# A change to a kernel

A Trainium2 kernel in raw Bass for eight cores. Each change is traced through the code before it is run; then its result is given, and at the end why.

## The inputs

The reference program's inputs, by name, type and shape, before any split over the cores:

~~~text
L0_attn_a_x: float32 [8, 2048, 1024]
L0_attn_a_Wq: float32 [1024, 1024]
L0_attn_a_Wk: float32 [1024, 1024]
L0_attn_a_Wv: float32 [1024, 1024]
L0_attn_b_norm1_w: float32 [1024]
L0_attn_b_Wq: float32 [1024, 1024]
L0_attn_b_Wk: float32 [1024, 1024]
L0_attn_b_Wv: float32 [1024, 1024]
L0_attn_b_beta_w: float32 [1024, 1]
L0_attn_b_beta_b: float32 [1]
L0_attn_b_Wo: float32 [1024, 1024]
L0_attn_b_alpha_logit: float32 [1024]
L0_attn_b_norm2_w: float32 [1024]
L0_attn_b_w_gate: float32 [1024, 2048]
L0_attn_b_w_up: float32 [1024, 2048]
L0_attn_b_w_down: float32 [2048, 1024]
L0_ffn_w_router: float32 [1024]
L0_ffn_W1: float32 [1024, 4096]
L0_ffn_b1: float32 [4096]
L0_ffn_W2: float32 [4096, 1024]
L0_ffn_b2: float32 [1024]
~~~

## The kernel

This version passes the check below. Parts that the changes do not touch are left out, as marked.

~~~python
import numpy as np
import ml_dtypes
from contextlib import ExitStack
import concourse.bass as bass
import concourse.mybir as mybir
from concourse.bass_utils import run_bass_kernel_spmd
F32 = mybir.dt.float32
BF16 = mybir.dt.bfloat16
I32 = mybir.dt.int32
AF = mybir.ActivationFunctionType
ALU = mybir.AluOpType
AX = mybir.AxisListType.X
BF = ml_dtypes.bfloat16
P = 128
B = 8
T = 2048
D = 1024
# ... lines 18 to 22 left out
ND = D // P
# ... lines 24 to 30 left out
def build_consts():
    c = {}
    c['ident16'] = np.eye(P, dtype=np.float32).astype(BF)
    c['ident32'] = np.eye(P, dtype=np.float32)
    c['ones32'] = np.ones((P, P), dtype=np.float32)
    jj = np.arange(P)[:, None]
    ii = np.arange(P)[None, :]
    c['mask_jle'] = (jj <= ii).astype(np.float32).astype(BF)
    c['mask_gt'] = (jj > ii).astype(np.float32).astype(BF)
    c['mask_jlt'] = (jj < ii).astype(np.float32).astype(BF)
    c['ones16'] = np.ones((P, 1), dtype=np.float32).astype(BF)
    tok = np.arange(P)[:, None] + P * np.arange(NT)[None, :]
    c['nlater'] = (T - 1 - tok).astype(np.float32)
    c['tokbig'] = (2 * T + tok).astype(np.float32)
    c['lane16'] = np.tile(np.arange(P, dtype=np.float32), (P, 1)).astype(BF)
    perm = np.zeros((P, 32), dtype=np.float32)
    perm[:, 0:8] = np.arange(8)
    perm[:, 8:15] = P * np.arange(1, 8)
# ... lines 49 to 55 stand in the diff
    c['mean_scale'] = np.tile(np.array(mean_scale, dtype=np.float32), (P, 1))
    return c
SIGNALS = [
    [('a_wv0', 16), ('ab_xrl0', 64), ('ab_m_dmm', 64)],
    [('ab_m_lst', 3)],
# ... lines 61 to 95 left out
    [('a_xadd1', 64), ('ab_wo_ld', 16), ('ab_wg1', 16)],
    [('a_xadd2', 48), ('ab_wq_ld', 16), ('ab_wu1', 16)],
    [('a_xadd3', 48)],
    [('a_xlast', 32)],
    [('a_xsum', 2)],
# ... lines 101 to 110 stand in the diff
    [('ab_uev1', 16)],
    [('ab_omm', 16)],
    [('ab_oev', 16)],
    [('ab_xl', 16)],
    [('ab_xin0', 32)],
# ... lines 116 to 172 left out
    [('ab_xst1', 16)],
    [('ab_xst2', 16)],
    [('ab_xst3', 16)],
    [('zrow', 16)],
    [('v0_ldw1', 64), ('v1_ldw1', 64)],
# ... lines 178 to 184 stand in the diff
class Mem:
    def __init__(self, nc, es):
        self.nc = nc
        self.es = es
    def sb(self, name, shape, dtype):
        return self.es.enter_context(self.nc.sbuf_tensor(name, list(shape), dtype))
    def ps(self, name, shape, dtype=F32):
        return self.es.enter_context(self.nc.psum_tensor(name, list(shape), dtype))
def build_nc():
# ... lines 194 to 196 left out
    wD = {}
    for nm, shape in [('aWq', [D, D]), ('aWk', [D, D]), ('aWv', [D, D]), ('f_router', [1, D]), ('fW1', [D, FF]), ('fb1', [P, FF // P]), ('fW2', [FF, D]), ('fb2', [1, D]), ('b_n1', [P, D // P]), ('bWq', [D, D]), ('bWk', [D, D]), ('bWv', [D, D]), ('b_betaw', [P, D // P]), ('b_betab', [1, 1]), ('bWo', [D, D]), ('b_alpha', [P, D // P]), ('b_n2', [P, D // P]), ('b_gate', [D, HID]), ('b_up', [D, HID]), ('b_down', [HID, D])]:
        wD[nm] = nc.dram_tensor(nm, shape, F32, kind='ExternalInput').ap()
    cD = {}
    for nm, arr in consts.items():
        dt = BF16 if arr.dtype == BF else F32
        cD[nm] = nc.dram_tensor('c_' + nm, list(arr.shape), dt, kind='ExternalInput').ap()
# ... lines 204 to 209 left out
    with es:
        b = Mem(nc, es)
        emit(b, consts, cD, wD, x_all, out, sel_dram, upd_dram, y_dram)
    return nc
def emit(b, consts, cD, wD, x_all, out, sel_dram, upd_dram, y_dram):
# ... lines 215 to 223 left out
    def sem(name):
        return handles[name]
    def at(name, count):
        return bases[name] + count
# ... lines 228 to 233 left out
    cS = {}
    for nm, arr in consts.items():
        dt = BF16 if arr.dtype == BF else F32
        cS[nm] = b.sb('cs_' + nm, arr.shape, dt)
# ... lines 238 to 263 left out
    def at_kib(name, shape, dtype, kib):
        return nc.alloc_sbuf_tensor_at(name, list(shape), dtype, offset=arena + int(kib * 1024))
# ... lines 266 to 273 left out
    r_bcs = [at_kib('r_bc', (P, D), F32, 120), at_kib('r_bc1', (P, D), F32, 130.25)]
# ... lines 275 to 294 left out
    def center_router(v, r_bc):
        v.tensor_reduce(out=m_red[:, 0:1], in_=r_bc[:, :], axis=AX, op=ALU.add)
        v.drain()
        v.tensor_scalar(out=m_red[:, 0:1], in0=m_red[:, 0:1], scalar1=-1.0 / D, scalar2=None, op0=ALU.mult)
        v.drain()
        v.tensor_scalar(out=r_bc[:, :], in0=r_bc[:, :], scalar1=m_red[:, 0:1], scalar2=None, op0=ALU.add)
        v.drain()
    def router_dot_tile(v, inv, tt, i):
        v.scalar_tensor_tensor(out=dot_scrs[inv][i % 2], in0=x_tok[:, tt * D:(tt + 1) * D], scalar=1.0, in1=r_bcs[inv][:, :],
                               op0=ALU.mult, op1=ALU.mult, accum_out=m_dot[:, tt:tt + 1])
        if i % 2 == 1:
            v.drain()
    def emit_attn_a():
# ... lines 308 to 349 left out
        def attn_a_sync(s):
            s.dma_start(out=upd_dram.ap()[0:1, :], in_=cD['zrow']).then_inc(sem('zrow'), 16)
            for h in range(4):
                s.dma_start(out=wv32[:, 2 * h * D:2 * (h + 1) * D].rearrange('p (k n) -> p k n', k=2),
                            in_=wD['aWv'].rearrange('(k p) n -> p k n', p=P)[:, 2 * h:2 * h + 2, :]).then_inc(sem(f'a_wv{h}'), 16)
# ... lines 355 to 373 left out
        def attn_a_gpsimd(g):
# ... lines 375 to 377 left out
            for nm in consts:
                g.dma_start(out=cS[nm][:, :], in_=cD[nm]).then_inc(sem('ld_c'), 16)
            g.wait_ge(sem('a_wvmm'), at('a_wvmm', 1))
            g.dma_start(out=wq16[:, :].rearrange('p (k n) -> p k n', k=ND),
                        in_=wD['aWq'].rearrange('(k p) n -> p k n', p=P)).then_inc(sem('a_wq'), 16)
            for gi in range(NGRP):
                g.wait_ge(sem('a_coef'), at('a_coef', gi + 1))
                for j in range(4):
# ... lines 386 to 390 left out
                    g.tensor_scalar(out=diag_of(n), in0=cS['ident32'][:, :], scalar1=coef[:, n:n + 1], scalar2=1.0,
                                    op0=ALU.mult, op1=ALU.mult).then_inc(sem('a_diag'), 1)
                if gi == NGRP - 2:
                    g.wait_ge(sem('a_ymm'), at('a_ymm', ymm_no(4 * (NT - 2) + 3)))
                    g.wait_ge(sem('a_z'), at('a_z', NT - 1))
                    g.dma_start(out=wk16[:, :].rearrange('p (k n) -> p k n', k=ND),
                                in_=wD['aWk'].rearrange('(k p) n -> p k n', p=P)).then_inc(sem('a_wk'), 16)
            g.wait_ge(sem('a_ytr'), at('a_ytr', NT))
            g.dma_start(out=r_bcs[0][:, :], in_=wD['f_router'][0, :].partition_broadcast(P)).then_inc(sem('v0_ldr'), 16)
            g.dma_start(out=b2_bcs[0][:, :], in_=wD['fb2'][0, :].partition_broadcast(P)).then_inc(sem('v0_ldb2'), 16)
            g.dma_start(out=fb1_s[:, :], in_=wD['fb1']).then_inc(sem('ld_fb1'), 16)
            for i in range(NT - 2):
# ... lines 403 to 407 left out
                g.dma_start(out=x_tok[:, tt * D:(tt + 1) * D], in_=x_all[0, tt * P:(tt + 1) * P, :],
                            accum_op=ALU.add).then_inc(sem(f'a_xadd{i % 4}'), 16)
# ... lines 410 to 412 left out
            g.dma_start(out=mod_buf[0]['w1'][:, :].rearrange('p (k n) -> p k n', k=ND),
                        in_=wD['fW1'].rearrange('(k p) n -> p k n', p=P)[:, :, 0:D]).then_inc(sem('v0_ldw1'), 16)
        @blk.scalar
        def attn_a_scalar(s):
# ... lines 417 to 441 left out
            def z_scale(tt):
# ... lines 443 to 446 left out
                s.activation(out=z_of(tt), in_=x_tile(n), func=AF.Identity, scale=coef[:, n:n + 1]).then_inc(sem('a_z'), 1)
# ... lines 448 to 489 left out
        def attn_a_tensor(t):
            t.wait_ge(sem('ld_c'), at('ld_c', total('ld_c')))
# ... lines 492 to 568 left out
        def attn_a_vector(v):
# ... lines 570 to 591 left out
            def coefs(gi):
# ... lines 593 to 601 left out
                v.tensor_tensor(out=coef[:, c0:c0 + 4], in0=dotw[:, c0:c0 + 4], in1=inv8[:, c0:c0 + 4],
                                op=ALU.mult).then_inc(sem('a_coef'), 1)
# ... lines 604 to 630 left out
            v.wait_ge(sem('ld_c'), at('ld_c', total('ld_c')))
# ... lines 632 to 664 left out
            for c in range(ND):
                sc = s_fm[:, (c % 2) * T:(c % 2 + 1) * T]
                v.wait_ge(sem('a_mmm'), at('a_mmm', c + 1))
                v.tensor_tensor_scan(out=sc[:, 1:T], data0=decay[:, 1:T], data1=mps[c % 2][:, 1:T], initial=0.0,
                                     op0=ALU.mult, op1=ALU.add).then_inc(sem('a_scan'), 1)
# ... lines 670 to 672 left out
                for side in range(2):
                    tt = c + side * (NT // 2)
                    v.tensor_tensor(out=x_tok[:, tt * D:(tt + 1) * D], in0=x_tok[:, tt * D:(tt + 1) * D],
                                    in1=sc[:, side::2], op=ALU.mult).then_inc(sem('a_prod'), 1)
# ... lines 677 to 681 left out
            for side in range(2):
                tt = ND - 1 + side * (NT // 2)
                v.tensor_tensor(out=x_tok[:, tt * D:(tt + 1) * D], in0=x_tok[:, tt * D:(tt + 1) * D],
                                in1=x_last[:, side * D:(side + 1) * D], op=ALU.add).then_inc(sem('a_xsum'), 1)
# ... lines 686 to 737 left out
    def norm_scales(v, g):
# ... lines 739 to 744 left out
        v.scalar_tensor_tensor(out=bsc[:, 4 * g:4 * g + 4], in0=mean4, scalar=-1.0, in1=ab_sq8[:, 8 * g + 4:8 * g + 8],
                               op0=ALU.mult, op1=ALU.mult).then_inc(sem('ab_asc'), 1)
    def emit_mod(inv):
        V = f'v{inv}_'
# ... lines 749 to 777 left out
        def mod_gpsimd(g):
# ... lines 779 to 785 left out
            if inv == 0:
                g.dma_start(out=w2[:, :].rearrange('p (k n) -> p k n', k=ND),
                            in_=wD['fW2'].rearrange('(k p) n -> p k n', p=P)[:, 0:ND, :]).then_inc(sem(V + 'ldw2'), 16)
            for q in range(1, NQ4):
                g.wait_ge(sem(V + 'h1mm'), at(V + 'h1mm', up0[q]))
                g.dma_start(out=w1[:, :].rearrange('p (k n) -> p k n', k=ND),
                            in_=wD['fW1'].rearrange('(k p) n -> p k n', p=P)[:, :, q * D:(q + 1) * D]).then_inc(sem(V + 'ldw1'), 16)
                g.wait_ge(sem(V + 'h2mm'), at(V + 'h2mm', 16 * q))
                g.dma_start(out=w2[:, :].rearrange('p (k n) -> p k n', k=ND),
                            in_=wD['fW2'].rearrange('(k p) n -> p k n', p=P)[:, q * ND:(q + 1) * ND, :]).then_inc(sem(V + 'ldw2'), 16)
                if inv == 0 and q == 1:
                    g.dma_start(out=bwk[:, :].rearrange('p (k n) -> p k n', k=ND), in_=wD['bWk'].rearrange('(k p) n -> p k n', p=P)).then_inc(sem('ab_wk_ld'), 16)
                    g.dma_start(out=n1w, in_=wD['b_n1']).then_inc(sem('ab_vecs'), 16)
                    g.dma_start(out=n2w, in_=wD['b_n2']).then_inc(sem('ab_vecs'), 16)
                    g.dma_start(out=alph, in_=wD['b_alpha']).then_inc(sem('ab_vecs'), 16)
                    g.dma_start(out=btw, in_=wD['b_betaw']).then_inc(sem('ab_vecs'), 16)
                    g.dma_start(out=swv_tmp[0:1, 0:1], in_=wD['b_betab']).then_inc(sem('ab_vecs'), 16)
                if inv == 0 and q == 2:
                    g.wait_ge(sem(V + 'h2ev'), at(V + 'h2ev', 16))
                    g.dma_start(out=bwv[:, :].rearrange('p (k n) -> p k n', k=ND), in_=wD['bWv'].rearrange('(k p) n -> p k n', p=P)).then_inc(sem('ab_wv_ld'), 16)
            if inv == 0:
                g.wait_ge(sem('zrow'), at('zrow', 16))
                g.wait_ge(sem(V + 'gidx'), at(V + 'gidx', 1))
                for tt in range(NT):
# ... lines 810 to 814 left out
                    g.indirect_dma_start(out=x_tok[:, tt * D:(tt + 1) * D], out_offset=None, in_=upd_dram.ap()[0:1 + P * min(tt + 1, 8), :],
                                         in_offset=bass.IndirectOffsetOnAxis(idx_add[:, tt:tt + 1], axis=0), bounds_check=bcz_reg,
                                         oob_is_err=True, compute_op=ALU.add).then_inc(sem(f'ab_xin{tt // 2}'), 16)
            else:
                g.wait_ge(sem(V + 'xst'), at(V + 'xst', 64))
                for rt in range(8):
                    g.wait_ge(sem(V + 'h2ev'), at(V + 'h2ev', 48 + 2 * rt + 2))
                    g.indirect_dma_start(out=out, out_offset=bass.IndirectOffsetOnAxis(idx_sel[:, rt:rt + 1], axis=0),
                                         in_=acc[:, rt * D:(rt + 1) * D], in_offset=None, bounds_check=bc2_reg, oob_is_err=True,
                                         compute_op=ALU.add).then_inc(sem(V + 'sadd'), 16)
# ... lines 825 to 847 left out
        def mod_vector(v):
# ... lines 849 to 858 left out
            v.tensor_tensor(out=m_score[:, :], in0=m_dot[:, :], in1=st['rstd'][:, :], op=ALU.mult).then_inc(sem(V + 'score'), 1)
            v.scalar_tensor_tensor(out=st['nmr'][:, :], in0=ag2[:, 0::2], scalar=mean_f, in1=st['rstd'][:, :], op0=ALU.mult, op1=ALU.mult)
            v.tensor_scalar(out=st['rstd1'][:, :], in0=st['rstd'][:, :], scalar1=1.0, scalar2=None, op0=ALU.add).then_inc(sem(V + 'nmr'), 1)
            v.drain()
            v.memset(rk[:, 0:256], 0.0)
            def score_diag(g):
                v.tensor_tensor(out=sdg[:, g * 512:(g + 1) * 512].rearrange('p (q t) -> p q t', q=4),
                                in0=cS['ident32'][:, :].unsqueeze(1).to_broadcast([P, 4, P]),
                                in1=m_score[:, 4 * g:4 * g + 4].unsqueeze(2).to_broadcast([P, 4, P]), op=ALU.mult).then_inc(sem(V + 'sdiag'), 1)
# ... lines 868 to 879 left out
            def rank_finish():
# ... lines 881 to 889 left out
                v.tensor_tensor_scan(out=m_cum[:, 1:NT], data0=cS['ones32'][:, 0:NT - 1], data1=m_flag[:, 0:NT - 1],
                                     initial=0.0, op0=ALU.mult, op1=ALU.add).then_inc(sem(V + 'flag'), 1)
                v.scalar_tensor_tensor(out=m_nb[:, :], in0=m_flag[:, :], scalar=0.0, in1=cS['tokbig'][:, :], op0=ALU.is_equal, op1=ALU.mult)
            def token_rows():
# ... lines 894 to 915 left out
                if inv == 0:
                    v.scalar_tensor_tensor(out=idx_add[:, :], in0=pos[:, 0:NT], scalar=1.0, in1=m_flag[:, :],
                                           op0=ALU.add, op1=ALU.mult).then_inc(sem(V + 'gidx'), 1)
# ... lines 919 to 936 left out
            for m in range(64):
# ... lines 938 to 943 left out
                if q == 0:
                    v.tensor_tensor(out=a_, in0=h2ps[m % 4][:, :], in1=b2_bc[:, h * 512:(h + 1) * 512],
                                    op=ALU.add).then_inc(sem(V + 'h2ev'), 1)
                else:
                    if q == 1 and h == 0:
                        v.wait_ge(sem(V + 'scl'), at(V + 'scl', rt + 1))
                    v.scalar_tensor_tensor(out=a_, in0=h2ps[m % 4][:, :], scalar=w_sel[:, rt:rt + 1], in1=a_,
                                           op0=ALU.mult, op1=ALU.add).then_inc(sem(V + 'h2ev'), 1)
# ... lines 952 to 954 left out
        def mod_scalar(s):
# ... lines 956 to 964 left out
            for tt in range(NT):
                s.activation(out=x_tok[:, tt * D:(tt + 1) * D], in_=x_tok[:, tt * D:(tt + 1) * D], func=AF.Identity,
                             scale=st['rstd1'][:, tt:tt + 1], bias=st['nmr'][:, tt:tt + 1]).then_inc(sem(V + 'xln'), 1)
            s.wait_ge(sem('ld_fb1'), at('ld_fb1', 16))
            for q, u, ft, r0, w in ((q, u, *unit) for q in range(NQ4) for u, unit in enumerate(ups[q])):
# ... lines 970 to 975 left out
                if q == 1 and u >= 8:
                    rt = u - 8
                    s.wait_ge(sem(V + 'h2ev'), at(V + 'h2ev', 2 * rt + 2))
                    s.activation(out=acc[:, rt * D:(rt + 1) * D], in_=acc[:, rt * D:(rt + 1) * D], func=AF.Identity,
                                 scale=w_sel[:, rt:rt + 1]).then_inc(sem(V + 'scl'), 1)
        @blk.tensor
        def mod_tensor(t):
# ... lines 983 to 986 left out
            def score_rows(g):
                t.wait_ge(sem(V + 'sdiag'), at(V + 'sdiag', 4 - g))
                t.matmul(bc[:, g * 512:(g + 1) * 512], lhsT=cS['ones32'][:, :], rhs=sdg[:, g * 512:(g + 1) * 512],
                         start=True, stop=True).then_inc(sem(V + 'bc'), 1)
            score_rows(3)
            for J in range(NT - 1, -1, -1):
# ... lines 993 to 996 left out
                for I in range(J, NT):
                    ii = t.matmul(rk[:, J * 16 + I:J * 16 + I + 1], lhsT=cmp_[:, c0 + (I - J) * P:c0 + (I - J + 1) * P],
                                  rhs=cS['ones16'][:, :], start=True, stop=True)
                ii.then_inc(sem(V + 'rks'), 1)
            t.wait_ge(sem(V + 'flag'), at(V + 'flag', 1))
            t.matmul(pos[:, 0:NT], lhsT=cS['mask_jlt'][:, :], rhs=m_flag[:, :], start=True, stop=False)
            t.matmul(pos[:, 0:NT], lhsT=cS['ones32'][:, :], rhs=m_cum[:, :], start=False, stop=True).then_inc(sem(V + 'pos'), 1)
# ... lines 1004 to 1009 left out
            def sel_transpose(c):
# ... lines 1011 to 1013 left out
                for dt in range(ND):
                    ii = t.transpose(out=selps[c % 2][:, dt * P:(dt + 1) * P], in_=sel_tok[:, c * SELW + dt * P:c * SELW + (dt + 1) * P],
                                     identity=cS['ident16'][:, :])
# ... lines 1017 to 1051 left out
    def m_group_sums(v, lo, hi):
# ... lines 1053 to 1056 left out
        v.tensor_tensor(out=ab_ms[:, lo:hi], in0=ag2[:, 2 * lo:2 * hi:2], in1=ag2[:, 2 * lo:2 * hi:2], op=ALU.mult)
        v.drain()
        v.scalar_tensor_tensor(out=ab_ms[:, lo:hi], in0=ag2[:, 2 * lo + 1:2 * hi:2], scalar=1e-06, in1=ab_ms[:, lo:hi],
                               op0=ALU.add, op1=ALU.add)
# ... lines 1061 to 1066 left out
    def m_normalize(s, tt):
        if tt >= 2:
            s.wait_ge(sem('ab_m_htr'), at('ab_m_htr', tt - 1))
        s.activation(out=m_rot[tt % 2][:, :], in_=x_tok[:, tt * D:(tt + 1) * D], func=AF.Identity,
                     scale=ab_rstd[:, tt:tt + 1]).then_inc(sem('ab_m_hem'), 1)
    def m_transpose(t, tt):
# ... lines 1073 to 1075 left out
        for dt in range(ND):
            ii = t.transpose(out=mtr[tt % 2][:, dt * P:(dt + 1) * P], in_=m_rot[tt % 2][:, dt * P:(dt + 1) * P],
                             identity=cS['ident16'][:, :])
        ii.then_inc(sem('ab_m_htr'), 1)
    def m_evict(v, tt):
        v.wait_ge(sem('ab_m_htr'), at('ab_m_htr', tt + 1))
        sb, tl = divmod(tt, 4)
        v.tensor_tensor(out=xfm16[:, sb * 4096:(sb + 1) * 4096].rearrange('p (dt t) -> p dt t', dt=ND)[:, :, tl * P:(tl + 1) * P],
                        in0=mtr[tt % 2][:, :].rearrange('p (dt t) -> p dt t', dt=ND),
                        in1=n2w.unsqueeze(2).to_broadcast([P, ND, P]), op=ALU.mult).then_inc(sem('ab_m_hev'), 1)
    def emit_attnb():
        V = 'ab_'
        NSB = 4
        SROWS = NT // 2
        v_fm = at_kib('v_fm', (P, ND * T), BF16, 0)
        q_fm = at_kib('q_fm', (P, ND * T), BF16, 0)
        u_tok = at_kib('u_tok', (P, NT * D), BF16, 98)
# ... lines 1093 to 1121 left out
        def w_ps(i, h):
            return bank[2 * (i % 2) + h]
# ... lines 1124 to 1127 left out
        def first_of(i):
            return i // SROWS * SROWS
# ... lines 1130 to 1141 left out
        def tiles_of(I):
            lst = []
            for j in range(first_of(4 * I), 4 * I + 4):
                if j < 4 * I + 3:
                    lst.append(('g', I, j))
                lst.append(('q', I, j))
            return lst
        def row_tiles(i):
            I, il = divmod(i, 4)
            if I + 1 >= NSB:
                return []
            lst = tiles_of(I + 1)
# ... lines 1154 to 1162 stand in the diff
        order = tiles_of(0) + [x for i in range(NT) for x in row_tiles(i)]
        place = {x: sum(side_of(*y) == side_of(*x) for y in order[:n]) for n, x in enumerate(order)}
        def tile_no(kind, I, j):
            return place[kind, I, j]
        M_TILES = {12: ((), (0, 1)), 13: ((2, 3), (4, 5)), 14: ((6, 7), (8, 9)), 15: ((10, 11), (12, 13))}
# ... lines 1168 to 1170 left out
        def attn_b_gpsimd(g):
            g.wait_ge(sem(V + 'hem'), at(V + 'hem', 4))
            g.wait_ge(sem(V + 'xst0'), at(V + 'xst0', 16))
            g.dma_start(out=bwo.rearrange('p (k n) -> p k n', k=ND), in_=wD['bWo'].rearrange('(k p) n -> p k n', p=P)).then_inc(sem(V + 'wo_ld'), 16)
            g.wait_ge(sem(V + 'hem'), at(V + 'hem', 8))
            g.wait_ge(sem(V + 'xst1'), at(V + 'xst1', 16))
            g.dma_start(out=bwq.rearrange('p (k n) -> p k n', k=ND), in_=wD['bWq'].rearrange('(k p) n -> p k n', p=P)).then_inc(sem(V + 'wq_ld'), 16)
# ... lines 1178 to 1197 left out
        def attn_b_vector(v):
            def h_evict(tt):
                v.wait_ge(sem(V + 'htr'), at(V + 'htr', tt + 1))
                sb, tl = divmod(tt, 4)
                v.tensor_tensor(out=h_fm[:, sb * 4096:(sb + 1) * 4096].rearrange('p (dt t) -> p dt t', dt=ND)[:, :, tl * P:(tl + 1) * P],
                                in0=htr[tt % 2][:, :].rearrange('p (dt t) -> p dt t', dt=ND),
                                in1=n1w.unsqueeze(2).to_broadcast([P, ND, P]), op=ALU.mult).then_inc(sem(V + 'hev'), 1)
# ... lines 1205 to 1235 left out
            v.tensor_scalar(out=ab_eb[:, :], in0=ab_asig[:, :], scalar1=-1.0, scalar2=1.0, op0=ALU.mult, op1=ALU.add)
            v.drain()
            v.wait_ge(sem(V + 'bmm'), at(V + 'bmm', 1))
            v.tensor_copy(ab_bb[:, 0:1], bank[2][:, NT:NT + 1]).then_inc(sem(V + 'bbv'), 1)
            for c in range(ND):
                v.wait_ge(sem(V + 'vmm'), at(V + 'vmm', c + 1))
                v.tensor_tensor_scan(out=v_fm[:, c * T:(c + 1) * T], data0=ab_eb[:, c:c + 1].to_broadcast([P, T]), data1=big[c % 2][:, :],
                                     initial=0.0, op0=ALU.mult, op1=ALU.add).then_inc(sem(V + 'vscan'), 1)
# ... lines 1244 to 1250 stand in the diff
            for g in range(4):
                v.wait_ge(sem(V + 'dgmm'), at(V + 'dgmm', g + 1))
                for q in range(4):
                    k = 4 * g + q
                    v.scalar_tensor_tensor(out=inv_p[:, k * P:(k + 1) * P], in0=dgram[g][:, q * P:(q + 1) * P], scalar=1.0,
                                           in1=cS['ident32'][:, :], op0=ALU.mult, op1=ALU.mult, accum_out=ab_ss[:, k:k + 1])
# ... lines 1257 to 1262 left out
            v.scalar_tensor_tensor(out=ab_negc, in0=ab_q2[:, :], scalar=-1.0, in1=ab_beta[:, :], op0=ALU.mult, op1=ALU.mult)
            v.drain()
            for k in range(NT):
                ii = v.scalar_tensor_tensor(out=inv_p[:, k * P:(k + 1) * P], in0=dgram[k // 4][:, k % 4 * P:(k % 4 + 1) * P],
                                            scalar=ab_negc[:, k:k + 1], in1=cS['mask_gt'][:, :], op0=ALU.mult, op1=ALU.mult)
# ... lines 1268 to 1270 left out
            for g, kind, lev in INV:
                cols = slice(g * 512, (g + 1) * 512)
                k = 6 * g + lev
                if kind == 'T':
                    v.wait_ge(sem(V + 'invT'), at(V + 'invT', g + 1))
                    v.tensor_copy(inv_pt, bank0h[:, :])
                    v.tensor_tensor(out=inv_mt[:, cols].rearrange('p (q t) -> p q t', q=4), in0=bank0h[:, :].rearrange('p (q t) -> p q t', q=4),
                                    in1=cS['ident16'][:, :].unsqueeze(1).to_broadcast([P, 4, P]), op=ALU.add).then_inc(sem(V + 'invTe'), 1)
# ... lines 1279 to 1284 left out
                else:
                    v.wait_ge(sem(V + 'invC'), at(V + 'invC', k))
                    v.drain()
                    v.tensor_tensor(out=inv_mt[:, cols], in0=bankC[:, :], in1=inv_mt[:, cols], op=ALU.add).then_inc(sem(V + 'invCe'), 1)
                    if lev == 6:
                        v.drain()
                        for q in range(4):
                            kk = 4 * g + q
                            ii = v.tensor_scalar(out=inv_mt[:, kk * P:(kk + 1) * P], in0=inv_mt[:, kk * P:(kk + 1) * P],
                                                 scalar1=ab_negc[:, kk:kk + 1], scalar2=None, op0=ALU.mult)
                        if g == 3:
                            ii.then_inc(sem(V + 'MT'), 1)
            def qk_evict(I, j):
# ... lines 1298 to 1301 left out
                if j >= 4 * I:
                    ii = v.tensor_tensor(out=dst[:, jj * P:(jj + 1) * P], in0=bankQ[:, jj * P:(jj + 1) * P],
                                         in1=cS['mask_jle'][:, :], op=ALU.mult)
# ... lines 1305 to 1312 left out
            def o_add(i):
                v.wait_ge(sem(V + 'xl'), at(V + 'xl', i + 1))
                v.wait_ge(sem(V + 'omm'), at(V + 'omm', i + 1))
                for h in range(2):
                    lo = i * D + h * 512
                    ii = v.tensor_tensor(out=x_tok[:, lo:lo + 512], in0=o_ps[h][:, :], in1=x_tok[:, lo:lo + 512], op=ALU.add)
                ii.then_inc(sem(V + 'oev'), 1)
            def x_stats(i):
                bn_tile_hook(v, i)
                if i in M_GROUP:
                    m_group_sums(v, *M_GROUP[i])
            for kind, I, j in tiles_of(0):
# ... lines 1325 to 1332 stand in the diff
                for kind, I, j in lst[0:2]:
                    if kind == 'q':
                        qk_evict(I, j)
                v.wait_ge(sem(V + 'umm0'), at(V + 'umm0', i + 1))
                v.tensor_copy(u_tok[:, i * D:i * D + 512], w_ps(i, 0)[:, :]).then_inc(sem(V + 'uev0'), 1)
                if i >= 1:
                    o_add(i - 1)
                later = [(I, j) for kind, I, j in lst[2:] if kind == 'q']
# ... lines 1341 to 1346 left out
                for kind, h, c in lst[2:]:
# ... lines 1348 to 1354 left out
        def attn_b_scalar(s):
            def h_tile(tt):
# ... lines 1357 to 1360 left out
                s.activation(out=m_rot[tt % 2][:, :], in_=x_tok[:, tt * D:(tt + 1) * D], func=AF.Identity,
                             scale=asc[:, tt:tt + 1], bias=bsc[:, tt:tt + 1]).then_inc(sem(V + 'hem'), 1)
            def k_evict(n):
                sb, c = divmod(n, ND)
                s.wait_ge(sem(V + 'kmm'), at(V + 'kmm', n + 1))
                s.activation(out=fm_sb(k_fm, sb, c), in_=pj[n % 4][:, :], func=AF.Identity).then_inc(sem(V + 'kev'), 1)
# ... lines 1367 to 1389 left out
            for n in range(64):
                s.wait_ge(sem(V + 'pmm'), at(V + 'pmm', n + 1))
                if n < 32:
                    tt, h = divmod(n, 2)
                    ii = s.activation(out=u_tok[:, tt * D + h * 512:tt * D + (h + 1) * 512], in_=pj[n % 4][:, :], func=AF.Identity,
                                      scale=ab_kn[:, tt:tt + 1])
                else:
                    sb, c = divmod(n - 32, ND)
                    ii = s.activation(out=fm_sb(q_fm, sb, c), in_=pj[n % 4][:, :], func=AF.Identity)
                ii.then_inc(sem(V + 'pev'), 1)
            def g_evict(I, j):
# ... lines 1401 to 1403 left out
                s.activation(out=g_tile(I, j)[:, lo:512], in_=bankG[:, lo:512], func=AF.Identity).then_inc(sem(V + 'tev0'), 1)
            def k_tok_evict(I, j):
                s.wait_ge(sem(V + 'tmm0'), at(V + 'tmm0', tile_no('k', I, j) + 1))
                s.activation(out=k_tok[:, j * D:(j + 1) * D], in_=mtr[0][:, :], func=AF.Identity).then_inc(sem(V + 'tev0'), 1)
            def s_evict(h, c):
                s.wait_ge(sem(V + 'tmm0'), at(V + 'tmm0', tile_no('s', h, c) + 1))
                s.activation(out=s_st[:, c * D + h * 512:c * D + (h + 1) * 512], in_=bankG[:, :], func=AF.Identity).then_inc(sem(V + 'tev0'), 1)
            for kind, I, j in tiles_of(0):
# ... lines 1412 to 1419 stand in the diff
                for tt in M_TILES.get(i, ((), ()))[1]:
                    m_normalize(s, tt)
                for kind, I, j in lst[0:2]:
                    if kind == 'k':
                        k_tok_evict(I, j)
                    if kind == 'g':
                        g_evict(I, j)
                s.wait_ge(sem(V + 'umm1'), at(V + 'umm1', i + 1))
                s.activation(out=u_tok[:, i * D + 512:(i + 1) * D], in_=w_ps(i, 1)[:, :], func=AF.Identity).then_inc(sem(V + 'uev1'), 1)
                s.wait_ge(sem(V + f'xrl{i % 4}'), at(V + f'xrl{i % 4}', 16 * (i // 4 + 1)))
                s.activation(out=x_tok[:, i * D:(i + 1) * D], in_=x_tok[:, i * D:(i + 1) * D], func=AF.Identity, scale=ab_s1[:, i:i + 1],
                             bias=ab_nb[:, i:i + 1]).then_inc(sem(V + 'xl'), 1)
                for kind, I, j in lst[2:]:
                    if kind == 'g':
                        g_evict(I, j)
                    if kind == 's' and j % 2 == 0:
                        s_evict(I, j)
                for tt in M_TILES.get(i + 1, ((), ()))[0]:
                    m_normalize(s, tt)
        @blk.tensor
        def attn_b_tensor(t):
            def h_transpose(tt):
# ... lines 1442 to 1444 left out
                for dt in range(ND):
                    ii = t.transpose(out=htr[tt % 2][:, dt * P:(dt + 1) * P], in_=m_rot[tt % 2][:, dt * P:(dt + 1) * P],
                                     identity=cS['ident16'][:, :])
# ... lines 1448 to 1460 left out
            for g in range(4):
# ... lines 1462 to 1465 left out
                if g == 3:
                    t.wait_ge(sem(V + 'vecs'), at(V + 'vecs', 80))
                    ii = t.matmul(bank[2][:, NT:NT + 1], lhsT=cS['ones32'][0:1, :], rhs=swv_tmp[0:1, 0:1], start=True, stop=True)
# ... lines 1469 to 1511 left out
            def inv_piece(g, kind, lev):
# ... lines 1513 to 1515 left out
                if kind == 'T':
                    t.wait_ge(sem(V + 'P0'), at(V + 'P0', g + 1))
                    for q in range(4):
                        ii = t.transpose(out=bank0h[:, pt4[q]], in_=inv_p[:, blk4[q]], identity=cS['ident16'][:, :])
# ... lines 1520 to 1555 left out
            def k_turn(I, j):
                t.wait_ge(sem(V + 'tev0'), at(V + 'tev0', tile_no('k', I, j)))
                for dt in range(ND):
                    ii = t.transpose(out=mtr[0][:, dt * P:(dt + 1) * P], in_=fm_tile(k_fm, j, dt), identity=cS['ident16'][:, :])
                ii.then_inc(sem(V + 'tmm0'), 1)
            def s_tile(h, c):
                side = side_of('s', h, c)
                t.wait_ge(sem(V + f'tev{side}'), at(V + f'tev{side}', tile_no('s', h, c)))
                if c == 0:
                    t.wait_ge(sem(V + f'uev{h}'), at(V + f'uev{h}', SROWS))
                if h == 0 and c == 0:
                    t.wait_ge(sem(V + 'tev0'), at(V + 'tev0', tile_no('k', 1, SROWS - 1) + 1))
                for j in range(SROWS):
                    ii = t.matmul((bankG, bankQ)[side][:, :], lhsT=k_tok[:, j * D + c * P:j * D + (c + 1) * P],
                                  rhs=u_tok[:, j * D + h * 512:j * D + (h + 1) * 512], start=j == 0, stop=j == SROWS - 1)
# ... lines 1571 to 1575 left out
                    s_tile(I, j)
                else:
                    kq_tile(kind, I, j)
            def w_first(i):
                I, il = divmod(i, 4)
# ... lines 1581 to 1610 stand in the diff
                I, il = divmod(i, 4)
                if i >= 1:
                    t.wait_ge(sem(V + 'oev'), at(V + 'oev', i))
                t.wait_ge(sem(V + 'tev1'), at(V + 'tev1', tile_no('q', I, 4 * I + 3) + 1))
                for h in range(2):
                    t.wait_ge(sem(V + f'uev{h}'), at(V + f'uev{h}', i + 1))
                    if i >= SROWS:
                        for c in range(ND):
                            t.matmul(o_ps[h][:, :], lhsT=fm_tile(q_fm, i, c), rhs=s_st[:, c * D + h * 512:c * D + (h + 1) * 512],
                                     start=c == 0, stop=False)
                    for j in range(first_of(i), i + 1):
                        ii = t.matmul(o_ps[h][:, :], lhsT=qk_tile(I, j)[:, il * P:(il + 1) * P],
                                      rhs=u_tok[:, j * D + h * 512:j * D + (h + 1) * 512], start=j == 0, stop=j == i)
                ii.then_inc(sem(V + 'omm'), 1)
# ... lines 1625 to 1631 stand in the diff
                lst = row_tiles(i)
                for x in lst[0:2]:
                    side_tile(*x)
                for tt in M_TILES.get(i, ((), ()))[0]:
                    m_transpose(t, tt)
# ... lines 1637 to 1644 left out
                if i + 1 < NT:
                    I1 = (i + 1) // 4
                    if i + 1 < 4 or (i + 1) % 4:
                        t.wait_ge(sem(V + 'tev0'), at(V + 'tev0', tile_no('g', I1, 4 * I1 + 2) + 1))
                        w_first(i + 1)
                        for x in lst[2:]:
                            side_tile(*x)
                    else:
                        for x in lst[2:]:
                            side_tile(*x)
                        t.wait_ge(sem(V + 'tev0'), at(V + 'tev0', tile_no('g', I1, 4 * I1 + 2) + 1))
                        w_first(i + 1)
# ... lines 1657 to 1659 left out
    def emit_mlp():
        V = 'ab_'
# ... lines 1662 to 1664 left out
        def mlp_vector(v):
# ... lines 1666 to 1676 left out
            v.wait_ge(sem('v1_ldr'), at('v1_ldr', 16))
            center_router(v, r_bcs[1])
            for fh in range(2):
                for tb in range(NTB):
                    gidx = fh * NTB + tb
                    for ft in range(ND):
# ... lines 1683 to 1686 left out
                        ii = v.tensor_tensor(out=prod_t[:, ft * 512:(ft + 1) * 512], in0=psA[2 + ft % 2][:, 0:512], in1=gate_t[:, ft * 512:(ft + 1) * 512], op=ALU.mult)
                        ii.then_inc(sem(V + 'm_pev'), 1)
                    for ttl in range(4):
# ... lines 1690 to 1692 left out
                        for nh in range(2):
# ... lines 1694 to 1697 left out
                            v.tensor_tensor(out=xh, in0=src, in1=xh, op=ALU.add).then_inc(sem(V + 'm_xadd'), 1)
# ... lines 1699 to 1709 left out
        def mlp_scalar(s):
# ... lines 1711 to 1725 left out
            for tt in range(NT - 4, NT - 1):
# ... lines 1727 to 1729 left out
                s.activation(out=gate_t[:, 3 * D:4 * D], in_=xt, func=AF.Identity, scale=1.0 / (32.0 * D), accum_out=mean)
# ... lines 1731 to 1733 left out
                s.activation(out=mean, in_=mean, func=AF.Identity, scale=32.0).then_inc(sem(V + 'm_lst'), 1)
# ... lines 1735 to 1777 left out
        def mlp_gpsimd(g):
            def load_gate(fh):
                g.dma_start(out=wg_buf[:, :].rearrange('p (k n) -> p k n', k=ND), in_=wD['b_gate'].rearrange('(k p) n -> p k n', p=P)[:, :, fh * D:(fh + 1) * D]).then_inc(sem(V + f'wg{fh}'), 16)
            def load_up(fh):
                g.dma_start(out=wu_buf[:, :].rearrange('p (k n) -> p k n', k=ND), in_=wD['b_up'].rearrange('(k p) n -> p k n', p=P)[:, :, fh * D:(fh + 1) * D]).then_inc(sem(V + f'wu{fh}'), 16)
            def load_down(fh):
                g.dma_start(out=wd_buf[:, :].rearrange('p (k n) -> p k n', k=ND), in_=wD['b_down'].rearrange('(k p) n -> p k n', p=P)[:, fh * ND:(fh + 1) * ND, :]).then_inc(sem(V + f'wd{fh}'), 16)
            g.wait_ge(sem(V + 'omm'), at(V + 'omm', NT // 2))
            load_gate(0)
            load_up(0)
# ... lines 1788 to 1797 stand in the diff
                        in_=wD['fW2'].rearrange('(k p) n -> p k n', p=P)[:, 0:ND, :]).then_inc(sem('v1_ldw2'), 16)
            for tt in range(NT):
                if tt == NT - 4:
                    g.wait_ge(sem(V + 'm_gmm'), at(V + 'm_gmm', 8 * NTB))
                    load_gate(1)
                    g.wait_ge(sem(V + 'm_umm'), at(V + 'm_umm', 8 * NTB))
# ... lines 1804 to 1810 left out
                g.dma_start(out=x_tok[:, tt * D:(tt + 1) * D], in_=y_dram[tt * P:(tt + 1) * P, :],
                            accum_op=ALU.add).then_inc(sem(V + f'pk{tt % 4}'), 16)
# ... lines 1813 to 1815 left out
            g.dma_start(out=b2_bcs[1][:, :], in_=wD['fb2'][0, :].partition_broadcast(P)).then_inc(sem('v1_ldb2'), 16)
# ... lines 1817 to 1820 left out
def kernel(L0_attn_a_x, L0_attn_a_Wq, L0_attn_a_Wk, L0_attn_a_Wv, L0_attn_b_norm1_w, L0_attn_b_Wq, L0_attn_b_Wk, L0_attn_b_Wv, L0_attn_b_beta_w, L0_attn_b_beta_b, L0_attn_b_Wo, L0_attn_b_alpha_logit, L0_attn_b_norm2_w, L0_attn_b_w_gate, L0_attn_b_w_up, L0_attn_b_w_down, L0_ffn_w_router, L0_ffn_W1, L0_ffn_b1, L0_ffn_W2, L0_ffn_b2):
    x = np.ascontiguousarray(np.asarray(L0_attn_a_x, dtype=np.float32))
# ... lines 1823 to 1827 left out
    for nm, arr in consts.items():
        common['c_' + nm] = np.ascontiguousarray(arr)
    common['c_zrow'] = np.zeros((1, D), dtype=np.float32)
    in_maps = []
    for c in range(B):
        m = dict(common)
        m['x_all'] = np.ascontiguousarray(np.concatenate([x[c:c + 1], x[:c], x[c + 1:]]))
        in_maps.append(m)
    res = run_bass_kernel_spmd(nc, in_maps, core_ids=list(range(B)))
    return np.stack([np.asarray(res.results[c]['out']) for c in range(B)], axis=0)
~~~

## The check

Each version is built for the chip and then run in the instruction-level simulator with its race detector on. The run must end, and the outputs must be finite and agree with the reference within bounds. A version can fail by a data race, a semaphore race, a deadlock, NaN or inf, wrong values, a read of memory that it has not written, or a refusal by the build. The simulator fills memory that was never written with NaN and refuses most reads of bytes that still belong to an earlier tile. The race detector takes semaphore waits and drains, with what follows from them, as order. Queue order serves between TensorE's matmuls and transposes, except in the row-tile case below; on another engine it does not order a compute instruction's write after an earlier compute instruction's read, whatever the distance. It also counts as data races, when nothing orders them, two engines on one PSUM bank and 32-partition quadrant, reads included; two matmuls from different row tiles of one tiling mode into one bank and quadrant; and two Pool instructions in which different Q7 cores both read or both write the same 16 partitions, the cores being counted from each operand's start partition. A wait on an engine's compute instruction covers its earlier compute instructions. Most reads of SBUF or PSUM bytes last written under another tensor's name are refused, padding included.

## Change 1, to the kernel above

~~~diff
--- before.py
+++ after.py
@@ -49,7 +49,6 @@
     perm[:, 15:31] = P * np.arange(NT)
     perm[:, 31] = np.arange(P)
     c['perm'] = perm
-    c['nident16'] = (-np.eye(P, dtype=np.float32)).astype(BF)
     c['eps_ln'] = np.full((P, 1), 1e-05, dtype=np.float32)
     c['eps_rms'] = np.full((P, 1), 1e-06, dtype=np.float32)
     mean_scale = [-1.0 if bi in DVE_STATS else -32.0 for bi in range(B)]
@@ -101,10 +100,10 @@
     [('a_tstat', 15), ('ab_tev0', 36)],
     [('ab_tmm1', 32)],
     [('ab_tev1', 32)],
-    [('ab_wmm0', 16)],
-    [('ab_wmm1', 16)],
-    [('ab_wev0', 16)],
-    [('ab_wev1', 16)],
+    [('ab_wmm0', 15)],
+    [('ab_wmm1', 15)],
+    [('ab_wev0', 15)],
+    [('ab_wev1', 15)],
     [('ab_umm0', 16)],
     [('ab_umm1', 16)],
     [('ab_uev0', 16)],
@@ -178,7 +177,7 @@
     [('v0_ldw2', 64), ('v1_ldw2', 64)],
     [('v0_ldr', 16), ('v1_ldr', 16)],
     [('v0_ldb2', 16), ('v1_ldb2', 16)],
-    [('ld_c', 240)],
+    [('ld_c', 224)],
     [('ld_fb1', 16)],
     [('ab_m_pow', 1)],
 ]
@@ -1154,9 +1153,9 @@
             n = len(lst)
             lst = lst[il * n // 4:(il + 1) * n // 4]
             if i < SROWS:
-                lst = [('k', I, i)] + lst
+                lst = lst + [('k', I, i)]
             if i == SROWS - 1:
-                lst = lst + [('s', h, c) for h in range(2) for c in range(ND)]
+                lst = [lst[0], lst[2], lst[1]] + [('s', h, c) for h in range(2) for c in range(ND)]
             return lst
         def side_of(kind, I, j):
             return {'g': 0, 'k': 0, 'q': 1, 's': j % 2}[kind]
@@ -1244,7 +1243,7 @@
             v.wait_ge(sem(V + 'wo_ld'), at(V + 'wo_ld', 16))
             for dt in range(ND):
                 ii = v.tensor_scalar(out=bwo[:, dt * D:(dt + 1) * D], in0=bwo[:, dt * D:(dt + 1) * D], scalar1=ab_asig[:, dt:dt + 1],
-                                     scalar2=None, op0=ALU.mult)
+                                     scalar2=-1.0, op0=ALU.mult, op1=ALU.mult)
             ii.then_inc(sem(V + 'wos'), 1)
             for j in range(4):
                 v.wait_ge(sem(V + f'xst{j}'), at(V + f'xst{j}', 16))
@@ -1325,8 +1324,11 @@
                 if kind == 'q':
                     qk_evict(I, j)
             for i in range(NT):
-                v.wait_ge(sem(V + 'wmm0'), at(V + 'wmm0', i + 1))
-                v.tensor_copy(u_tok[:, i * D:i * D + 512], w_ps(i, 0)[:, :]).then_inc(sem(V + 'wev0'), 1)
+                if i >= 1:
+                    for h in range(2):
+                        v.wait_ge(sem(V + f'wmm{h}'), at(V + f'wmm{h}', i))
+                        uh = u_tok[:, i * D + h * 512:i * D + (h + 1) * 512]
+                        v.tensor_tensor(out=uh, in0=w_ps(i, h)[:, :], in1=uh, op=ALU.add).then_inc(sem(V + f'wev{h}'), 1)
                 lst = row_tiles(i)
                 for tt in M_TILES.get(i, ((), ()))[0]:
                     m_evict(v, tt)
@@ -1412,8 +1414,6 @@
                 if kind == 'g':
                     g_evict(I, j)
             for i in range(NT):
-                s.wait_ge(sem(V + 'wmm1'), at(V + 'wmm1', i + 1))
-                s.activation(out=u_tok[:, i * D + 512:(i + 1) * D], in_=w_ps(i, 1)[:, :], func=AF.Identity).then_inc(sem(V + 'wev1'), 1)
                 lst = row_tiles(i)
                 if i - 2 in M_GROUP:
                     m_group_root(s, *M_GROUP[i - 2])
@@ -1581,30 +1581,29 @@
                 for h in range(2):
                     if i >= 2:
                         t.wait_ge(sem(V + f'uev{h}'), at(V + f'uev{h}', i - 1))
-                    ii = t.matmul(w_ps(i, h)[:, :], lhsT=cS['nident16'][:, :], rhs=u_tok[:, i * D + h * 512:i * D + (h + 1) * 512],
-                                  start=True, stop=i == 0)
                     if i >= SROWS:
                         if i == SROWS and h == 0:
                             for side in range(2):
                                 t.wait_ge(sem(V + f'tev{side}'), at(V + f'tev{side}', tile_no('s', 1, ND - 2 + side) + 1))
                         for c in range(ND):
                             ii = t.matmul(w_ps(i, h)[:, :], lhsT=fm_tile(k_fm, i, c), rhs=s_st[:, c * D + h * 512:c * D + (h + 1) * 512],
-                                          start=False, stop=i == SROWS and c == ND - 1)
-                    if i % SROWS == 0:
+                                          start=c == 0, stop=i == SROWS and c == ND - 1)
+                    if i == SROWS:
                         ii.then_inc(sem(V + f'wmm{h}'), 1)
                     for j in range(first_of(i), i - 1):
                         t.matmul(w_ps(i, h)[:, :], lhsT=g_tile(I, j)[:, il * P:(il + 1) * P],
-                                 rhs=u_tok[:, j * D + h * 512:j * D + (h + 1) * 512], start=False, stop=False)
+                                 rhs=u_tok[:, j * D + h * 512:j * D + (h + 1) * 512], start=j == 0, stop=False)
             def w_last(i):
                 I, il = divmod(i, 4)
                 for h in range(2):
                     t.wait_ge(sem(V + f'uev{h}'), at(V + f'uev{h}', i))
                     j = i - 1
                     t.matmul(w_ps(i, h)[:, :], lhsT=g_tile(I, j)[:, il * P:(il + 1) * P],
-                             rhs=u_tok[:, j * D + h * 512:j * D + (h + 1) * 512], start=False, stop=True).then_inc(sem(V + f'wmm{h}'), 1)
+                             rhs=u_tok[:, j * D + h * 512:j * D + (h + 1) * 512], start=j == 0, stop=True).then_inc(sem(V + f'wmm{h}'), 1)
             def u_solve(i):
                 for h in range(2):
-                    t.wait_ge(sem(V + f'wev{h}'), at(V + f'wev{h}', i + 1))
+                    if i >= 1:
+                        t.wait_ge(sem(V + f'wev{h}'), at(V + f'wev{h}', i))
                     t.matmul(w_ps(i, h)[:, :], lhsT=inv_mt[:, i * P:(i + 1) * P], rhs=u_tok[:, i * D + h * 512:i * D + (h + 1) * 512],
                              start=True, stop=True).then_inc(sem(V + f'umm{h}'), 1)
             def o_row(i):
@@ -1625,7 +1624,6 @@
             for x in tiles_of(0):
                 kq_tile(*x)
             t.wait_ge(sem(V + 'MT'), at(V + 'MT', 1))
-            w_first(0)
             for i in range(NT):
                 if i % SROWS:
                     w_last(i)
@@ -1788,10 +1786,10 @@
             g.memset(half1[:, :], 0.5)
             g.drain()
             g.wait_ge(sem(V + 'omm'), at(V + 'omm', NT))
+            g.dma_start(out=r_bcs[1][:, :], in_=wD['f_router'][0, :].partition_broadcast(P)).then_inc(sem('v1_ldr'), 16)
             load_down(0)
             g.wait_ge(sem(V + 'm_ms'), at(V + 'm_ms', 5))
             g.tensor_tensor(out=ab_rstd[:, NT - 1:NT], in0=ab_ms[:, NT - 1:NT], in1=half1[:, :], op=ALU.pow).then_inc(sem(V + 'm_pow'), 1)
-            g.dma_start(out=r_bcs[1][:, :], in_=wD['f_router'][0, :].partition_broadcast(P)).then_inc(sem('v1_ldr'), 16)
             g.dma_start(out=mod_buf[1]['w1'][:, :].rearrange('p (k n) -> p k n', k=ND),
                         in_=wD['fW1'].rearrange('(k p) n -> p k n', p=P)[:, :, 0:D]).then_inc(sem('v1_ldw1'), 16)
             g.dma_start(out=mod_buf[1]['w2'][:, :].rearrange('p (k n) -> p k n', k=ND),
~~~

### Trace

1. The hunks in order.
 - Consts: `nident16` goes, and `ld_c` goes from 240 to 224.
 - `ab_wmm0/1` and `ab_wev0/1` go from 16 to 15.
 - `row_tiles`: the `('k', I, i)` tile moves from the front of the row to its end, and row 7 becomes `[lst[0], lst[2], lst[1]]` plus the s tiles.
 - `bwo` gets a second factor of -1.0.
 - Vector: instead of copying half 0 of W, it adds both halves of W onto `u_tok`, for rows from 1 on.
 - Scalar: the W eviction of half 1 is removed.
 - Tensor: the negated-identity matmul goes, the start flags move, `u_solve(0)` loses its wait, and `w_first(0)` is removed.
 - Pool: the load of `r_bcs[1]` moves ahead of `load_down(0)`.

2. Consts count. Remaining entries: ident16, ident32, ones32, mask_jle, mask_gt, mask_jlt, ones16, nlater, tokbig, lane16, perm, eps_ln, eps_rms, mean_scale. That is 14, and 14 × 16 = 224, matching the new constant. `for nm in consts:` issues one increment of 16 each. No other printed line names `nident16`.

3. Does the sign still work? Before, W was -u_tok row + G·u. Now `bwo` is scaled by -alpha. `u_tok` is evicted from `pj` and scaled by `ab_kn`. The output adds `o_ps` straight to `x_tok`, with no later product by Wo printed, so Wo appears to be folded into these rows. The projection itself is in left-out lines. On that reading `u_tok` already holds the negated row, and `in0=w_ps(i, h), in1=uh, op=ALU.add` gives the same W. The factors are legal too: one pointer scalar and one fp32 immediate.

4. Semaphores wmm and wev. `w_first(8)` increments once per half through `if i == SROWS`. `w_last` runs for `i % SROWS` nonzero, rows 1..7 and 9..15. Total 15 per half. Vector row 1 waits wmm >= 1 and row 15 waits >= 15. It increments wev once per row from row 1, and `u_solve(i)` waits wev >= i. These agree.

5. Accumulation flags. Row 1: `w_first` has range(0, 0), so no matmul; `w_last(1)` has j = 0, start and stop both True. Row 2: j = 0 in `w_first` starts, and j = 1 in `w_last` stops. Row 8: c = 0 starts, c = 7 stops, range(8, 7) is empty. Row 9: c = 0 starts, and `w_last` j = 8 stops. Every group therefore opens with a start, which the Trainium skill's PSUM page requires for the first matmul of a group.

6. Is the vector's read of `u_tok` row i ordered after the scalar's write of it? The scalar's `pev` loop precedes its `tev0` increments. Before `w_first(1)` the tensor queue waits `tev0` at `tile_no('g', 0, 2) + 1` = 3, which covers the earlier scalar instructions, and vector waits a later wmm. The add has one PSUM input, which is allowed. For half 1, the chain from vector wev1 through tensor umm1 to scalar uev1 orders the second write. That closes the new add.

7. Now the row lists. `tiles_of(1)` is g0, q0, g1, q1, ..., g6, q6, q7: 15 entries, cut at 0, 3, 7, 11, 15.
 - Row 0, old: [k0, g0, q0, g1]. New: [g0, q0, g1, k0].
 - Row 1, new: [q1, g2, q2, g3, k1].
 - Rows 2 and 3: k is at index 4.
 - `tiles_of(2)` has 7 entries, cut at 0, 1, 3, 5, 7. Row 4: [g8, k4]. Row 5: [q8, g9, k5]. Row 6: [q9, g10, k6]. Row 7: [q10, k7, q11] plus s.

 So k now sits at index 2 or later in rows 0, 1, 2, 3, 5 and 6.

8. Who evicts a k at index 2 or later? The tensor queue turns every tile: `for x in lst[2:]: side_tile(*x)`, and `k_turn` increments `tmm0`. The scalar queue splits differently. In `for kind, I, j in lst[0:2]:` it handles `if kind == 'k': k_tok_evict(I, j)` and g. In `for kind, I, j in lst[2:]:` the only cases are `if kind == 'g'` and `if kind == 's' and j % 2 == 0`. There is no k case there, and that stretch of the scalar loop is printed without a gap. `k_tok_evict` is therefore never called for k0, and its `tev0` increment never happens.

9. Does a wait depend on that increment? Side 0 places, in `order`: g(0,0), g(0,1), g(0,2) = 0, 1, 2; row 0: g(1,0) = 3, g(1,1) = 4, k0 = 5; row 1: g(1,2) = 6, g(1,3) = 7, k1 = 8.
 - `k_turn` for k0 waits `tev0` >= 5. The scalar gives 3 from `tiles_of(0)` and 2 from row 0, so 5 is reachable and k0 is turned.
 - Nothing evicts k0, so `tev0` stays at 5 after row 0.
 - At most, row 1's g(1,2) and g(1,3) bring it to 7.
 - `k_turn` for k1 executes `t.wait_ge(sem(V + 'tev0'), at(V + 'tev0', tile_no('k', I, j)))` with place 8. 7 < 8.

10. Could a later scalar instruction supply the eighth? The next `tev0` increment is `g_evict(1, 4)` in row 2, place 9. Its wait on the tensor queue is in left-out lines, but before it the scalar's row 2 passes `s.wait_ge(sem(V + 'umm1'), at(V + 'umm1', i + 1))`, or earlier eviction work. Row 2's list is [q3, g4, q4, g5, k2], so g4 is in `lst[0:2]` and comes before that umm1 wait. If it waits `tmm0` for its own tile, as `k_tok_evict` and `s_evict` do, it needs 10, while the tensor queue stands at 8. Its source tile has not been computed, because the tensor queue has not passed k1. A cycle: tensor waits for scalar, and scalar for tensor. The left-out `kq_tile` may wait in the same form, in which case g(1,2) at place 6 already stops on 5; either way the queue halts in row 1.

11. The Pool move: `r_bc1` occupies 130.25 to 134.25 KiB and `u_tok` ends at 130 KiB (98 plus 32). Other users of that range are in left-out lines. It follows `omm` at NT, which the halted tensor queue never reaches, so it cannot be the first failure.

12. Weighing. The arithmetic changes of W, signs, flags and counts appear consistent. The reordered row lists put k tiles where the scalar's second loop has no k case, so `tev0` lags by one after row 0, and `k_turn` in row 1 waits for a value that cannot arrive. This holds on every schedule and precedes the Pool move. The forecast is a deadlock in the attention rows.

Verdict before the run: it deadlocks (chance of passing: 3 in 100).

### Result

The version deadlocked.

~~~text
DeadlockException: Deadlock detected!
simulate(): machine quiescent with 5 timeline(s) still parked — deadlock:
  Core 0: ACT waits for PE, PE waits for ACT.
  Core 0: ACT is stuck at I-6631 (EventSemaphore, just before kernel.py:1406): a_prod (Sem135) is 22 and must be >= 23. PE I-8810 (Matmult, kernel.py:1554) would add 1, but comes 8 instructions after I-8802, where PE is stuck; 29 more instructions would add to it.
  Core 0: PE is stuck at I-8802 (EventSemaphore, just before kernel.py:1554): a_tstat (Sem142) is 20 and must be >= 21. ACT I-6632 (Activation, kernel.py:1406) would add 1, but comes 1 instruction after I-6631, where ACT is stuck; 24 more instructions would add to it.
  Core 0: SP is stuck at I-5609 (EventSemaphore, just before kernel.py:1195): ab_xl (Sem155) is 1 and must be >= 2. ACT I-6636 (Activation, kernel.py:1430) would add 1, but comes 5 instructions after I-6631, where ACT is stuck; 14 more instructions would add to it.
  Core 0: PL is stuck at I-12727 (EventSemaphore, just before kernel.py:1778): ab_omm (Sem153) is 0 and must be >= 8. PE I-8815 (Matmult, kernel.py:1621) would add 1, but comes 13 instructions after I-8802, where PE is stuck; 15 more instructions would add to it.
  Core 0: DVE is stuck at I-6036 (EventSemaphore, just before kernel.py:1339): ab_umm0 (Sem149) is 1 and must be >= 2. PE I-8817 (Matmult, kernel.py:1607) would add 1, but comes 15 instructions after I-8802, where PE is stuck; 14 more instructions would add to it.
~~~

## Trying a fix

Step 8 found it: the scalar's `lst[2:]` loop has no k case. The message matches step 10's alternative: `a_tstat` 20 (likely `ab_tev0` 5 above base 15) stops PE at g(1,2), needing 21; ACT likely waits in `g_evict` for that tile, `a_prod` 22 against 23.

~~~diff
--- before.py
+++ after.py
@@ -1433,4 +1433,6 @@
                     if kind == 'g':
                         g_evict(I, j)
+                    if kind == 'k':
+                        k_tok_evict(I, j)
                     if kind == 's' and j % 2 == 0:
                         s_evict(I, j)
~~~

Every k tile is now evicted in list order, so `ab_tev0` follows the side 0 places and ends at 20 g + 8 k + 8 s = 36, its declared total. k7 stays in the first loop and is not evicted twice. The risk is a fault that the halt hid: the sign carried by `bwo`, or the earlier load into `r_bcs[1]`, whose other users of those bytes are left out. Both look likely to hold. Chance of passing: 84 in 100.

The patched version passed the check.

The pass confirms that the missing scalar eviction was the only thing that stopped this version under the check; it was not run on a chip. The patch cures the fault: each k tile in `lst[2:]` now gets its copy into `k_tok` and its `tev0` increment. It gives up no part of the change and adds no wait outside `k_tok_evict`. k7 needed no mending, since it stands in `lst[0:2]`. The forecast's doubts on the sign and on the load of `r_bcs[1]` rested partly on left-out lines; no run tested either hunk alone. The cause's "likely" on `a_tstat` is needless: the printed slot list puts `ab_tev0` behind its 15.

## Why change 1 failed

The rule comes from the code: each turned tile needs its eviction, because the next side-0 tile waits for a count that includes it. Before the change k stood at index 0 of its row, inside the scalar queue's `lst[0:2]`, the one slice with a k case. A chip would hang too, since the waits are real; the Trainium skill's page on debugging hangs lists unsatisfiable semaphore waits as a cause (not run).

The trace in hindsight. The forecast was right. Step 8 decided it.

Step 9's "At most, row 1's g(1,2) and g(1,3) bring it to 7" holds only as a loose bound: `tev0` stays at 5, since g(1,2) is itself blocked on 6, so the wait of `k_turn` for k1 is never reached. Step 10's "the tensor queue stands at 8" is wrong: 6 side-0 tiles are done. So is its "The next `tev0` increment is `g_evict(1, 4)`": the next one due is that of g(1,2). Its "before it the scalar's row 2 passes" the `umm1` wait is wrong too, as its own later sentence shows: g4 is in `lst[0:2]`, which the scalar queue handles before that wait. Its alternative, that g(1,2) "already stops on 5", is what the message shows. Step 12's "`k_turn` in row 1 waits" names the wrong wait; the queue halts earlier, at g(1,2).

Step 3's sign reading and step 10's alternative rested on left-out lines. The patched version keeps the sign change, flags, counts and Pool move, and passes with them together. No second fault showed.

To carry over. When a change moves an entry within a work list that several engines split by position, check on each engine that the slice it now falls into still handles its kind and makes the increment that later tiles wait for.
